# RWKV-style layer followed by a Mamba-style layer with routed experts

A Trainium2 kernel in raw Bass, and a series of changes to it. Each change is traced through the code, then its result is given.

The kernel takes the tokens in `G` groups of `N` columns and runs two layers over them, each as a software pipeline in which iteration `n` works on groups `f = n`, `m = n - 1` and `t = n - 2`. Every engine has its own program; those of the compute engines run the layers through `bodies` or `paired`, with the first and last iterations peeled and the middle in a `Fori` loop. The Tensor engine writes PSUM banks, the Scalar and Vector engines empty them into SBUF, where `tile` cuts each layer's buffers from one arena, and GpSimd takes a share of the SBUF-only work. Order between engines comes only from semaphores; outside the set-up their counts rise by a fixed number per group, so a wait there names a group and a step; waits made with `after` guard the reuse of a buffer.

## The inputs

The reference program's inputs, by name, type and shape:

~~~text
L0_attn_x: float32 [32, 256, 128]
L0_attn_time_decay: float32 [128, 1]
L0_attn_time_first: float32 [128, 1]
L0_attn_time_mix: float32 [1, 1, 128]
L0_attn_Wk: float32 [128, 128]
L0_attn_Wv: float32 [128, 128]
L0_attn_Wr: float32 [128, 128]
L0_attn_Wo: float32 [128, 128]
L0_ffn_k0: bool [256, 512]
L0_ffn_k1: bool [512, 512]
L0_ffn_k2: bool [512, 128]
L0_ffn_s0: float32 []
L0_ffn_s1: float32 []
L0_ffn_s2: float32 []
L1_attn_W_in: float32 [128, 512]
L1_attn_conv_w: float32 [256, 1, 4]
L1_attn_conv_b: float32 [256]
L1_attn_W_x: float32 [256, 288]
L1_attn_W_dt: float32 [16, 256]
L1_attn_b_dt: float32 [256]
L1_attn_W_out: float32 [256, 128]
L1_ffn_shared_up: float32 [2, 64, 128]
L1_ffn_shared_down: float32 [2, 128, 64]
L1_ffn_routed_up: float32 [16, 64, 128]
L1_ffn_routed_down: float32 [16, 128, 64]
L1_ffn_router_w: float32 [16, 128]
~~~

## The kernel

This version passes the check below. Parts that the changes do not touch are left out, as marked.

~~~python
from contextlib import ExitStack
import math
import concourse.bass as bass
from concourse import mybir
ALU = mybir.AluOpType
ACT = mybir.ActivationFunctionType
AX = mybir.AxisListType
F32 = mybir.dt.float32
F16 = mybir.dt.float16
BF16 = mybir.dt.bfloat16
U8 = mybir.dt.uint8
P = 128
EPS = 1e-5
ARENA = 25 * 1024
WK_EPS = 1e-9
K_CAP = 60.0
SP_CAP = 30.0
XS = 2.0 ** 11
W0S = 2.0 ** -4
W1S = 2.0 ** -9
FS = 4.0 * 2.0 ** 2
ZS = 2.0 ** -21
SEM_NAMES = """
x_loaded wq_loaded wa_loaded wk_loaded wb_loaded ident_ready const_ready rank_clear signs_ready chan_ready chain mix_ready w1_ready const_done
square_turned square_ready absmax_ready absmax_all scales_ready prep_turned prep_high prep_out prep_sbuf
bn_done
a_stat a_vareps a_rstd a_centred a_xn a_xnT a_prev a_xh a_xm a_xl a_k a_v a_r a_ek a_ekm a_kv a_scanK a_scanV
a_wkc a_kvc a_wk a_wkv a_thr a_sr a_ysr a_rec a_y a_z0 a_z1 a_hi0 a_hi1 a_lo0 a_relu a_low a_lo1 a_s a_f a_thf a_gp a_sg a_sgT a_x1
b_stat b_vareps b_rstd b_centred b_xn b_xnT b_xh b_xl b_xin b_res b_rout b_u0 b_conv b_xc b_xch b_xcl b_r
b_mx b_lg b_pe b_sum b_rs b_top b_fill b_rep b_gt b_gx b_gtT b_gate
b_up b_act b_actg b_actp b_down b_d b_xdt b_e b_em b_ln b_delta b_c b_cr b_z b_zh b_zl b_b b_bx b_scan b_y b_s b_g b_sg b_sgT b_out
stored
""".split()
def build(nc, A, out):
    B, T, C = A["L0_attn_x"].shape
    SEQ = 512 // T
    N = SEQ * T
    J = N // P
    G = B * T // N
    F = A["L0_ffn_k0"].shape[1]
    FC = F // P
    POOLED = 2
    DI = A["L1_attn_W_in"].shape[1] // 2
    IC = DI // P
    DS = A["L1_attn_W_dt"].shape[0]
    TAPS = A["L1_attn_conv_w"].shape[2]
    NR, E, _ = A["L1_ffn_routed_up"].shape
    NS = A["L1_ffn_shared_up"].shape[0]
    TOP_K = 4
    UC = (NS + NR) * E // P
    RC = NR * E // P
    assert G % 2 == 0
    GP = 3
    GV = RC - GP
    I_IN, I_UP, I_RW, I_WX, I_DT, I_CW, I_CB = range(7)
    NSC = 7
    XC_S, C_FAC, B_FAC, D_FAC = range(4)
    x_d = A["L0_attn_x"].rearrange("b t c -> (b t) c").rearrange("(g p j) c -> g p (j c)", p=P, j=J)
    out_d = out.rearrange("b t c -> (b t) c").rearrange("(g p j) c -> g p (j c)", p=P, j=J)
    with ExitStack() as ctx:
        def sb(name, shape, dt=F32):
            return ctx.enter_context(nc.sbuf_tensor(name, shape, dt))
        sem = {n: ctx.enter_context(nc.semaphore(n)) for n in SEM_NAMES}
        bank = [ctx.enter_context(nc.psum_tensor(f"bank{i}", [P, 512], F32)) for i in range(8)]
# ... lines 65 to 137 left out
        def tile(layer, shape, dt=F32):
            size = math.prod(shape[1:]) * (2 if dt in (F16, BF16) else 4) // 4
            flat = arena[0:shape[0], used[layer]:used[layer] + size]
            used[layer] += size
            flat = flat if dt == F32 else flat.bitcast(dt)
            names = "abcd"[:len(shape) - 1]
            if len(names) == 1:
                return flat
            return flat.rearrange(f"p ({' '.join(names)}) -> p {' '.join(names)}", **dict(zip(names, shape[1:])))
# ... lines 147 to 184 left out
        H = tile(1, [P, IC, N])
# ... lines 186 to 213 left out
        WQ_ALL, WA_ALL, WK_ALL, WB_ALL = (16 * len(w) for w in (loads_q, loads_a, loads_k, loads_b))
# ... lines 215 to 220 left out
        UB, NB = len(up_b), len(up_b) + len(dn_b)
# ... lines 222 to 228 left out
        def after(eng, semaphore, value):
            if not (isinstance(value, int) and value <= 0):
                eng.wait_ge(semaphore, value)
        def has(n):
            return not isinstance(n, int) or 0 <= n < G
        def at_most(n):
            return min(n, G) if isinstance(n, int) else n
        def bodies(eng, body, between={}):
            def peeled(n):
                body(n)
                if n in between:
                    between[n]()
            for n in range(3):
                peeled(n)
            with eng.Fori(3, G - 1) as n:
                body(n)
            for n in range(G - 1, G + 2):
                peeled(n)
        def paired(eng, body):
            for n in range(3):
                body(n, n % 2)
            with eng.Fori(0, (G - 4) // 2) as i:
                body(2 * i + 3, 1)
                body(2 * i + 4, 0)
            for n in range(G - 1, G + 2):
                body(n, n % 2)
        TAP_ORDER = ((0, 0), (0, 1), (1, 0), (0, 2), (1, 1), (1, 2))
        CONV_AT = {kt: i + 1 for i, kt in enumerate(TAP_ORDER)}
        CONV_DONE = [CONV_AT[k, TAPS - 2] for k in range(IC)]
        def xs_of(n):
            return x_all[:, bass.ds(n * N, N)]
        def seqs(ap):
            return ap.rearrange("p (s t) -> p s t", s=SEQ)
        @block.sync
        def _(sp):
            sp.dma_start(xs_of(0), x_d[0]).then_inc(sem["x_loaded"], 16)
            for dst, src in loads_q:
                sp.dma_start(dst, src).then_inc(sem["wq_loaded"], 16)
            sp.wait_ge(sem["x_loaded"], 16)
            sp.dma_start(xs_of(1), x_d[1]).then_inc(sem["x_loaded"], 16)
            sp.wait_ge(sem["rank_clear"], 2)
            for dst, src in loads_b:
                sp.dma_start(dst, src, allow_slow_non_contiguous=dst.shape[1] == IC).then_inc(sem["wb_loaded"], 16)
            with sp.Fori(2, G) as n:
                sp.wait_ge(sem["x_loaded"], n * 16)
                sp.dma_start(xs_of(n), x_d[bass.ds(n, 1)].rearrange("g p f -> (g p) f")).then_inc(sem["x_loaded"], 16)
            def store(n):
                sp.wait_ge(sem["b_out"], n + 1)
                dst = out_d[n] if isinstance(n, int) else out_d[bass.ds(n, 1)].rearrange("g p f -> (g p) f")
                sp.dma_start(dst, xs_of(n)).then_inc(sem["stored"], 16)
            for n in range(3):
                store(n)
            with sp.Fori(3, G) as n:
                store(n)
            sp.wait_ge(sem["stored"], 16 * G)
        @block.gpsimd
        def _(pool):
# ... lines 286 to 295 left out
            def normalise_step(n, ph, step):
                if step == 0:
                    pool.wait_ge(sem[ph + "stat"], n + 1)
                    g.tensor_tensor(ve[:, :], mv[:, :, 1], epsc[:, :], ALU.add).then_inc(sem[ph + "vareps"], 1)
                    pool.wait_ge(sem[ph + "vareps"], n + 1)
                    g.tensor_tensor(rstd[:, :], ve[:, :], neghalf[:, :], ALU.pow).then_inc(sem[ph + "rstd"], 1)
# ... lines 302 to 310 left out
            def normalise(n, ph):
                for step in range(3):
                    normalise_step(n, ph, step)
# ... lines 314 to 325 left out
            g.tensor_scalar(w1[:, :, :], k1_u[:, :, :], w1c[:, 0:1], w1c[:, 1:2], ALU.mult, ALU.add)
            g.tensor_scalar(w2[:, :, :], k2_u[:, :, :], 2.0, -1.0, ALU.mult, ALU.add).then_inc(sem["w1_ready"], 1)
            def layer0(n):
                f, m = n, n - 1
# ... lines 330 to 339 left out
                if has(f):
                    pool.wait_ge(sem["a_wkc"], f + 1)
                    pool.wait_ge(sem["a_scanK"], f + 1)
                    g.tensor_tensor(seqs(wk[:, :]), seqs(wkc[:, :]), Pk[:, :, 0:T], ALU.add).then_inc(sem["a_wk"], 1)
                    pool.wait_ge(sem["a_kvc"], f + 1)
                    pool.wait_ge(sem["a_scanV"], f + 1)
                    g.tensor_tensor(seqs(wkv[:, :]), seqs(kvc[:, :]), Pv[:, :, 0:T], ALU.add).then_inc(sem["a_wkv"], 1)
                    pool.wait_ge(sem["a_wkv"], f + 1)
                    pool.wait_ge(sem["a_sr"], f + 1)
                    g.tensor_tensor(ysr[:, :], wkv[:, :], sr[:, :], ALU.mult).then_inc(sem["a_ysr"], 1)
            def spread_of_rows(n):
                pool.wait_ge(sem["b_stat"], n + 1)
                g.tensor_tensor(ve[:, :], mv[:, :, 1], epsc[:, :], ALU.add).then_inc(sem["b_vareps"], 1)
                pool.wait_ge(sem["b_vareps"], n + 1)
                g.tensor_tensor(rstd[:, :], ve[:, :], neghalf[:, :], ALU.pow).then_inc(sem["b_rstd"], 1)
            def constants():
                pool.wait_ge(sem["absmax_ready"], NSC)
                g.partition_all_reduce(amax[:, :], amax[:, :], P, bass.bass_isa.ReduceOp.max).then_inc(sem["absmax_all"], 1)
            bodies(pool, layer0, {1: constants, G - 1: lambda: spread_of_rows(0)})
            def spread_gates(n):
                wide = [P, J, NR, P // NR]
                pool.wait_ge(sem["b_gt"], n + 1)
                pool.wait_ge(sem["b_rs"], n + 1)
                after(pool, sem["b_gtT"], n)
                g.tensor_tensor(gx[:, :, :, :], gt[:, :, :].unsqueeze(3).to_broadcast(wide),
                                rs[:, :].unsqueeze(2).unsqueeze(3).to_broadcast(wide), ALU.mult).then_inc(sem["b_gx"], 1)
            def layer1(n):
                f, m = n, n - 1
                if has(m):
                    for c in range(GP):
                        pool.wait_ge(sem["b_act"], UC * m + c + 2)
                        after(pool, sem["b_down"], UC * m)
                        pool.wait_ge(sem["b_gate"], m + 1)
                        g.tensor_tensor(prod[:, c, :], act[:, c + 1, :], gate[:, :], ALU.mult).then_inc(sem["b_actp"], 1)
                if has(f) and has(f + 1):
                    spread_of_rows(f + 1)
                if has(f):
                    spread_gates(f)
            bodies(pool, layer1)
        @block.scalar
        def _(actv):
            a = nc.scalar
            for dst, src in loads_a:
                actv.dma_start(dst, src).then_inc(sem["wa_loaded"], 16)
            actv.wait_ge(sem["wa_loaded"], WA_ALL)
            a.activation(sg_[:, :], scal[:, 0:2], ACT.Sign).then_inc(sem["signs_ready"], 1)
            a.activation(tch[:, 0:1], chan[:, 0:1], ACT.Exp).then_inc(sem["chan_ready"], 1)
            actv.wait_ge(sem["chan_ready"], 1)
            a.activation(tch[:, 1:2], tch[:, 0:1], ACT.Exp, scale=-1.0).then_inc(sem["chan_ready"], 1)
            a.activation(tch[:, 2:3], chan[:, 1:2], ACT.Exp).then_inc(sem["chan_ready"], 1)
            actv.wait_ge(sem["mix_ready"], 1)
            def high(layer, n, j):
                actv.wait_ge(sem[("a_z0", "a_z1")[layer]], FC * n + j + 1)
                if layer:
                    after(actv, sem["a_f"], n)
                src = b_Z[layer][j][:, :]
                if layer and j < POOLED:
                    after(actv, sem["a_low"], POOLED * n)
                    a.activation(relu[:, j, :], src, ACT.Relu).then_inc(sem["a_relu"], 1)
                    actv.wait_ge(sem["a_relu"], POOLED * n + j + 1)
                    src = relu[:, j, :]
                a.activation(hh[:, layer, j, :], src, ACT.Relu).then_inc(sem[("a_hi0", "a_hi1")[layer]], 1)
            def layer0(n):
                f, m = n, n - 1
                if has(f):
                    actv.wait_ge(sem["a_xnT"], f + 1)
                    after(actv, sem["a_xm"], f)
                    a.activation(prev[:, :, 1:T], seqs(b_T[:, :])[:, :, 0:T - 1], ACT.Copy,
                                 scale=tch[:, 3:4]).then_inc(sem["a_prev"], 1)
                    after(actv, sem["a_z0"], FC * f)
                    a.activation(xh[:, :], b_T[:, :], ACT.Copy, scale=XS).then_inc(sem["a_xh"], 1)
                if has(m):
                    high(1, m, 0)
                    high(1, m, 1)
                if has(f):
                    actv.wait_ge(sem["a_k"], f + 1)
                    after(actv, sem["a_ekm"], f)
                    a.activation(ek[:, :], b_K[:, :], ACT.Exp).then_inc(sem["a_ek"], 1)
                if has(m):
                    high(1, m, 2)
                if has(f):
                    actv.wait_ge(sem["a_ekm"], f + 1)
                    after(actv, sem["a_wk"], f)
                    a.activation(wkc[:, :], ekm[:, :], ACT.Copy, scale=tch[:, 2:3], bias=WK_EPS).then_inc(sem["a_wkc"], 1)
                if has(m):
                    high(1, m, 3)
                if has(f):
                    actv.wait_ge(sem["a_kv"], f + 1)
                    after(actv, sem["a_wkv"], f)
                    a.activation(kvc[:, :], kv[:, :], ACT.Copy, scale=tch[:, 2:3]).then_inc(sem["a_kvc"], 1)
                    actv.wait_ge(sem["a_r"], f + 1)
                    a.activation(thr[:, :], b_RX[:, :], ACT.Tanh, scale=0.5).then_inc(sem["a_thr"], 1)
                    high(0, f, 0)
                    actv.wait_ge(sem["a_thr"], f + 1)
                    after(actv, sem["a_ysr"], f)
                    a.activation(sr[:, :], thr[:, :], ACT.Copy, scale=0.5, bias=0.5).then_inc(sem["a_sr"], 1)
                    high(0, f, 1)
                    high(0, f, 2)
                    high(0, f, 3)
                if has(m):
                    actv.wait_ge(sem["a_f"], m + 1)
                    after(actv, sem["a_gp"], m)
                    if isinstance(m, int) and m == 0:
                        actv.wait_ge(sem["const_done"], 1)
                    a.activation(thf[:, :], b_F[:, :], ACT.Tanh, scale=c3[:, 2:3]).then_inc(sem["a_thf"], 1)
            def weights():
                turned_high(0)
                actv.wait_ge(sem["scales_ready"], 1)
                for i in range(UB):
# ... lines 449 to 452 left out
                    if i == UB - 1:
                        last = a.activation(rwH[:, :], (b_K, b_V)[i % 2][:, w:w + NR], ACT.Copy, scale=wsc[:, I_RW:I_RW + 1])
                    last.then_inc(sem["prep_high"], 1)
            def turned_high(n, par=0, ps=q_T):
                actv.wait_ge(sem["b_xnT"], n + 1)
                after(actv, sem["b_up"], UC * (n - 1))
                a.activation((xh, xh_)[par][:, :], ps[:, :], ACT.Copy, scale=XS).then_inc(sem["b_xh"], 1)
            bodies(actv, layer0, {G: weights})
            GELU_SET, EXP_SET, SILU_SET = "gelu_and_others", "natural_log_exp_and_others", "silu_and_others"
            def layer1(n, par):
                f, m, t = n, n - 1, n - 2
                def gates_out():
                    actv.wait_ge(sem["b_gtT"], f + 1)
                    after(actv, sem["b_actg"], GV * f)
                    after(actv, sem["b_actp"], GP * f)
                    a.activation(gate[:, :], q_Q[:, :], ACT.Copy).then_inc(sem["b_gate"], 1)
                def ffn_silu():
                    actv.wait_ge(sem["b_down"], UC * (t + 1))
                    after(actv, sem["b_sg"], t)
                    a.activation(gp[:, :], q_F[:, :], ACT.Silu).then_inc(sem["b_g"], 1)
                def conv_input(k):
                    actv.wait_ge(sem["b_xin"], IC * f + k + 1)
                    after(actv, sem["b_conv"], IC * f * (TAPS - 1))
                    after(actv, sem["b_xc"], IC * f)
                    a.activation(u[:, k, :], q_U[k][:, :], ACT.Identity, scale=cws[:, k, TAPS - 1:TAPS],
                                 bias=cb[:, k:k + 1]).then_inc(sem["b_u0"], 1)
                def res_silu(k):
                    actv.wait_ge(sem["b_res"], IC * f + k + 1)
                    if has(t):
                        actv.wait_ge(sem["b_cr"], IC * t + k + 1)
                    a.activation(r[:, par, k, :], (q_T, q_S)[k][:, :], ACT.Silu,
                                 scale=xinv[:, I_IN:I_IN + 1]).then_inc(sem["b_r"], 1)
                def high_z():
                    actv.wait_ge(sem["b_z"], m + 1)
                    after(actv, sem["b_b"], m)
                    a.activation(z[:, :], q_D[0][:, :], ACT.Copy, scale=ZS).then_inc(sem["b_zh"], 1)
                def step_size(k):
                    actv.wait_ge(sem["b_d"], IC * m + k + 1)
                    after(actv, sem["b_delta"], IC * m)
                    a.activation(xdt[:, k, :], q_D[1 - k][:, :], ACT.Identity, scale=fac[:, D_FAC:D_FAC + 1],
                                 bias=bdt[:, k:k + 1]).then_inc(sem["b_xdt"], 1)
                def conv_silu(k):
                    actv.wait_ge(sem["b_conv"], IC * f * (TAPS - 1) + CONV_DONE[k])
                    if has(t):
                        actv.wait_ge(sem["b_bx"], IC * t + IC)
                    a.activation(xc[:, par, k, :], u[:, k, :], ACT.Silu).then_inc(sem["b_xc"], 1)
                def exponential(k):
                    actv.wait_ge(sem["b_xdt"], IC * m + k + 1)
                    a.activation(e_[:, k, :], xdt[:, k, :], ACT.Exp).then_inc(sem["b_e"], 1)
                def logarithm(k):
                    actv.wait_ge(sem["b_em"], IC * m + k + 1)
                    a.activation(e_[:, k, :], e_[:, k, :], ACT.Ln, bias=1.0).then_inc(sem["b_ln"], 1)
                def high_xc(k):
                    actv.wait_ge(sem["b_xc"], IC * f + k + 1)
                    after(actv, sem["b_c"], IC * f)
                    a.activation(xch[:, k, :], xc[:, par, k, :], ACT.Copy, scale=fac[:, XC_S:XC_S + 1]).then_inc(sem["b_xch"], 1)
                def gelu(c):
                    actv.wait_ge(sem["b_up"], UC * f + c + 1)
                    if has(m):
                        if c > GP:
                            actv.wait_ge(sem["b_actg"], GV * m + c - GP)
                        elif c:
                            actv.wait_ge(sem["b_actp"], GP * m + c)
                        else:
                            actv.wait_ge(sem["b_down"], UC * m + 1)
                    a.activation(act[:, c, :], q_U[(c + 1) % 2][:, :], ACT.Gelu, scale=xinv[:, I_UP:I_UP + 1]).then_inc(sem["b_act"], 1)
                if has(t):
                    ffn_silu()
                if has(m):
                    high_z()
                if has(f):
                    conv_input(0)
# ... lines 525 to 539 left out
                if has(f):
                    actv.wait_ge(sem["b_lg"], f + 1)
                    after(actv, sem["b_gt"], f)
                    a.activation(pe_[:, :, 0:NR], lg[:, :, :], ACT.Exp, scale=xinv[:, I_RW:I_RW + 1]).then_inc(sem["b_pe"], 1)
                    high_xc(0)
                if has(m):
# ... lines 546 to 561 left out
        def _(dve):
            v = nc.vector
            steps = [0]
            def link(ins):
                steps[0] += 1
                ins.then_inc(sem["chain"], 1)
                dve.wait_ge(sem["chain"], steps[0])
            def row_stats(n):
                for j in range(J):
                    last = v.bn_stats(st[:, j, :], x_all[:, bass.ds(n * N + j * P, P)])
                last.then_inc(sem["bn_done"], 1)
            def row_moments(ready):
                for j in range(J):
                    last = v.bn_aggr(mv[:, j, :], st[:, j, :])
                last.then_inc(ready, 1)
# ... lines 577 to 580 left out
            def links(*instructions):
                for ins in instructions:
                    steps[0] += 1
                    ins.then_inc(sem["chain"], 1)
                dve.wait_ge(sem["chain"], steps[0])
            dve.wait_ge(sem["wa_loaded"], WA_ALL)
            v.tensor_scalar(tch[:, 3:4], chan[:, 2:3], -1.0, 1.0, ALU.mult, ALU.add).then_inc(sem["mix_ready"], 1)
            dve.wait_ge(sem["signs_ready"], 1)
            v.tensor_scalar(w1c[:, 0:1], sg_[:, 1:2], 2.0 * W1S, None, ALU.mult)
            v.tensor_scalar(w1c[:, 1:2], sg_[:, 1:2], -W1S, None, ALU.mult).then_inc(sem["w1_ready"], 1)
            dve.wait_ge(sem["wq_loaded"], WQ_ALL)
            links(v.tensor_scalar(w0c[:, :], sg_[:, 0:1], 2.0 * W0S, None, ALU.mult),
# ... lines 593 to 600 left out
            links(v.scalar_tensor_tensor(c3[:, 1:2], c3[:, 0:1], FS, scal[:, 2:3], ALU.mult, ALU.mult),
                  v.tensor_scalar(dec[:, 0:P], ones[:, :], tch[:, 1:2], None, ALU.mult),
                  v.tensor_scalar(dec[:, P:T], ones[:, 0:T - P], tch[:, 1:2], None, ALU.mult))
            v.tensor_scalar(c3[:, 2:3], c3[:, 1:2], 0.5, None, ALU.mult).then_inc(sem["const_done"], 1)
            def low(layer, n, j):
                dve.wait_ge(sem[("a_hi0", "a_hi1")[layer]], FC * n + j + 1)
                v.scalar_tensor_tensor(hl[:, layer, j, :], b_Z[layer][j][:, :], 0.0, hh[:, layer, j, :],
                                       ALU.max, ALU.subtract).then_inc(sem[("a_lo0", "a_lo1")[layer]], 1)
            def layer0(n):
                f, m, t = n, n - 1, n - 2
                ahead = has(f) and has(f + 1)
                if has(f):
                    dve.wait_ge(sem["a_xh"], f + 1)
                    after(dve, sem["a_r"], f)
                    v.scalar_tensor_tensor(xm[:, :], b_T[:, :], chan[:, 2:3], prev[:, :, :].rearrange("p s t -> p (s t)"),
                                           ALU.mult, ALU.add).then_inc(sem["a_xm"], 1)
                    if ahead:
                        dve.wait_ge(sem["x_loaded"], f * 16 + 32)
# ... lines 619 to 629 left out
                if has(t):
                    dve.wait_ge(sem["a_sgT"], t + 1)
                    v.tensor_tensor(xs_of(t), xs_of(t), b_RX[:, :], ALU.add).then_inc(sem["a_x1"], 1)
                if has(f):
                    dve.wait_ge(sem["a_ek"], f + 1)
                    after(dve, sem["a_wkc"], f)
                    v.tensor_scalar(ekm[:, :], ek[:, :], math.exp(K_CAP), None, ALU.min).then_inc(sem["a_ekm"], 1)
                    dve.wait_ge(sem["a_ekm"], f + 1)
                    dve.wait_ge(sem["a_v"], f + 1)
# ... lines 639 to 662 left out
                if has(m):
                    dve.wait_ge(sem["a_thf"], m + 1)
                    after(dve, sem["a_sg"], m)
                    v.scalar_tensor_tensor(gp[:, :], thf[:, :], 1.0, b_F[:, :], ALU.add, ALU.mult).then_inc(sem["a_gp"], 1)
                    dve.wait_ge(sem["a_gp"], m + 1)
                    dve.wait_ge(sem["a_s"], m + 1)
                    after(dve, sem["a_sgT"], m)
                    v.scalar_tensor_tensor(sg[:, :], b_S[:, :], c3[:, 2:3], gp[:, :], ALU.mult, ALU.mult).then_inc(sem["a_sg"], 1)
            def magnitudes():
                flat = "p a b -> p (a b)"
                dve.wait_ge(sem["wb_loaded"], WB_ALL)
                dve.wait_ge(sem["const_ready"], 9)
                for i, w in ((I_IN, w_in[:, :]), (I_UP, up_n[:, :, :].rearrange(flat)), (I_RW, rw_n[:, :]),
                             (I_WX, wx[:, :, :].rearrange(flat)), (I_DT, wdt[:, :]),
                             (I_CW, cw[:, :, :].rearrange(flat)), (I_CB, cb[:, :])):
                    v.tensor_reduce(amax[0:w.shape[0], i:i + 1], w, AX.X, ALU.max,
                                    apply_absolute_value=True).then_inc(sem["absmax_ready"], 1)
            def col(t, i):
                return t[:, i:i + 1]
# ... lines 682 to 684 left out
                def pow2_of(dst, src):
                    return v.tensor_scalar(dst.bitcast(mybir.dt.int32), src.bitcast(mybir.dt.int32), 0x7F800000,
                                           None, ALU.bitwise_and)
# ... lines 688 to 712 left out
                def halves(high, low, src, factor):
                    link(v.tensor_scalar(high, src, factor, None, ALU.mult))
                    return v.scalar_tensor_tensor(low, src, factor, high, ALU.mult, ALU.subtract)
# ... lines 716 to 750 left out
            def turned_low(n, par=0, ps=q_T):
                dve.wait_ge(sem["b_xh"], n + 1)
                after(dve, sem["b_up"], UC * (n - 1))
                v.scalar_tensor_tensor((xl, xl_)[par][:, :], ps[:, :], XS, (xh, xh_)[par][:, :], ALU.mult, ALU.subtract).then_inc(sem["b_xl"], 1)
            def normalised(n):
                dve.wait_ge(sem["b_rstd"], n + 1)
                after(dve, sem["b_xnT"], n)
                for j in range(J):
                    last = v.tensor_scalar(xn[:, j, :], x_all[:, bass.ds(n * N + j * P, P)], mv[:, j, 0:1],
                                           rstd[:, j:j + 1], ALU.subtract, ALU.mult)
                last.then_inc(sem["b_xn"], 1)
            bodies(dve, layer0, {0: magnitudes, 2: scales, G - 1: matrices, G: turned_matrices})
            def top_four(n):
                dve.wait_ge(sem["b_pe"], n + 1)
                v.reduce_sum(sm[:, :], pe_[:, :, 0:NR], AX.X).then_inc(sem["b_sum"], 1)
                for j in range(J):
                    last = v.max(top[:, j, :], pe_[:, j, 0:NR])
                last.then_inc(sem["b_top"], 1)
                dve.wait_ge(sem["b_top"], n + 1)
                v.memset(top[:, :, TOP_K:], -1.0).then_inc(sem["b_fill"], 1)
                dve.wait_ge(sem["b_sum"], n + 1)
                dve.wait_ge(sem["b_fill"], n + 1)
                v.reciprocal(rs[:, :], sm[:, :]).then_inc(sem["b_rs"], 1)
                for j in range(J):
                    last = v.match_replace(rep[:, j, :], top[:, j, :], pe_[:, j, :], 0.0)
                last.then_inc(sem["b_rep"], 1)
            def gates(n):
                dve.wait_ge(sem["b_rep"], n + 1)
                v.tensor_tensor(gt[:, :, :], pe_[:, :, 0:NR], rep[:, :, 0:NR], ALU.subtract).then_inc(sem["b_gt"], 1)
            def conv(n, k, t):
                if t == 0:
                    dve.wait_ge(sem["b_u0"], IC * n + k + 1)
                else:
                    dve.wait_ge(sem["b_conv"], IC * n * (TAPS - 1) + CONV_AT[k, t - 1])
                back = TAPS - 1 - t
                uk = seqs(u[:, k, :])[:, :, back:]
                v.scalar_tensor_tensor(uk, seqs(q_U[k][:, :])[:, :, 0:T - back], cws[:, k, t:t + 1], uk, ALU.mult, ALU.add)\
                    .then_inc(sem["b_conv"], 1)
            def layer1(n, par):
                f, m, t = n, n - 1, n - 2
                ahead = has(f) and has(f + 1)
                def gated(c):
                    dve.wait_ge(sem["b_act"], UC * m + c + 2)
                    after(dve, sem["b_down"], UC * m)
                    dve.wait_ge(sem["b_gate"], m + 1)
                    v.tensor_tensor(prod[:, c, :], act[:, c + 1, :], gate[:, :],
                                    ALU.mult).then_inc(sem["b_actg"], 1)
                def low_z():
                    dve.wait_ge(sem["b_zh"], m + 1)
                    v.scalar_tensor_tensor(z[32:64, :], q_D[0][32:64, :], ZS, z[32:64, :], ALU.mult,
                                           ALU.subtract).then_inc(sem["b_zl"], 1)
                def cap(k):
                    dve.wait_ge(sem["b_e"], IC * m + k + 1)
                    v.tensor_scalar(e_[:, k, :], e_[:, k, :], math.exp(SP_CAP), None, ALU.min).then_inc(sem["b_em"], 1)
                def softplus(k):
                    dve.wait_ge(sem["b_ln"], IC * m + k + 1)
                    v.tensor_tensor(delta[:, k, :], xdt[:, k, :], e_[:, k, :], ALU.max).then_inc(sem["b_delta"], 1)
                def output_weight(k):
                    dve.wait_ge(sem["b_c"], IC * m + k + 1)
                    dve.wait_ge(sem["b_r"], IC * m + k + 1)
                    after(dve, sem["b_y"], IC * m)
                    v.scalar_tensor_tensor(cr[:, k, :], q_D[1 - k][:, :], fac[:, C_FAC:C_FAC + 1], r[:, 1 - par, k, :],
                                           ALU.mult, ALU.mult).then_inc(sem["b_cr"], 1)
                def low_xc(k):
                    dve.wait_ge(sem["b_xch"], IC * f + k + 1)
                    v.scalar_tensor_tensor(xcl[:, k, :], xc[:, par, k, :], fac[:, XC_S:XC_S + 1], xch[:, k, :],
                                           ALU.mult, ALU.subtract).then_inc(sem["b_xcl"], 1)
                def scan_input(k):
                    v.scalar_tensor_tensor(bx[:, k, :], q_T[:, :], fac[:, B_FAC:B_FAC + 1], xc[:, 1 - par, k, :],
                                           ALU.mult, ALU.mult).then_inc(sem["b_bx"], 1)
                def state(k):
                    dve.wait_ge(sem["b_bx"], IC * m + k + 1)
                    dve.wait_ge(sem["b_delta"], IC * m + k + 1)
                    after(dve, sem["b_y"], IC * m)
                    for s in range(SEQ):
                        w = slice(s * T, (s + 1) * T)
                        last = v.tensor_tensor_scan(H[:, k, w], delta[:, k, w], bx[:, k, w], 0.0, ALU.mult, ALU.add)
                    last.then_inc(sem["b_scan"], 1)
                def output(k):
                    dve.wait_ge(sem["b_cr"], IC * m + k + 1)
                    dve.wait_ge(sem["b_scan"], IC * m + k + 1)
                    after(dve, sem["b_s"], m)
                    v.tensor_tensor(yb[:, k, :], H[:, k, :], cr[:, k, :], ALU.mult).then_inc(sem["b_y"], 1)
                if ahead:
                    if isinstance(f, int) and f == G - 2:
                        dve.wait_ge(sem["a_x1"], G)
                    row_stats(f + 1)
                if has(t):
                    dve.wait_ge(sem["b_g"], t + 1)
                    dve.wait_ge(sem["b_s"], t + 1)
                    after(dve, sem["b_sgT"], t)
                    v.tensor_tensor(sg[:, :], q_S[:, :], gp[:, :], ALU.mult).then_inc(sem["b_sg"], 1)
                if has(m):
                    low_z()
                if has(f):
# ... lines 846 to 848 left out
                    dve.wait_ge(sem["b_rout"], f + 1)
                    v.tensor_reduce(mx[:, :], lp, AX.X, ALU.max).then_inc(sem["b_mx"], 1)
                if ahead:
                    row_moments(sem["b_stat"])
                if has(f):
                    dve.wait_ge(sem["b_mx"], f + 1)
                    after(dve, sem["b_pe"], f)
                    v.tensor_tensor(lg[:, :, :], lp, mx[:, :].unsqueeze(2).to_broadcast([P, J, NR]),
                                    ALU.subtract).then_inc(sem["b_lg"], 1)
                if has(f):
                    for k, tap in TAP_ORDER[:3]:
                        conv(f, k, tap)
                if has(f):
                    for k, tap in TAP_ORDER[3:]:
                        conv(f, k, tap)
                if ahead:
                    normalised(f + 1)
                if has(m):
                    gated(GP)
                    gated(GP + 1)
                    output_weight(0)
                    gated(GP + 2)
                    cap(0)
                    cap(1)
                    output_weight(1)
                if has(f):
                    top_four(f)
                    gates(f)
                if has(t):
                    dve.wait_ge(sem["b_sgT"], t + 1)
                    v.tensor_tensor(xs_of(t), xs_of(t), q_Q[:, :], ALU.add).then_inc(sem["b_out"], 1)
                if has(m):
                    dve.wait_ge(sem["b_b"], m + 1)
                    scan_input(0)
                    scan_input(1)
                    gated(GP + 3)
                    gated(GP + 4)
                    softplus(0)
                    softplus(1)
                    state(0)
                    state(1)
                    output(0)
                    output(1)
                if has(f):
                    low_xc(0)
                    low_xc(1)
                if ahead:
                    turned_low(f + 1, 1 - par, q_D[1])
            paired(dve, layer1)
        @block.tensor
        def _(pe):
            def mm(ps, lhsT, rhs, start=True, stop=True):
                return nc.tensor.matmul(ps, lhsT, rhs, start=start, stop=stop)
            def split3(ps, wh, wl, h, l):
                mm(ps, wh, h, True, False)
                mm(ps, wh, l, False, False)
                return mm(ps, wl, h, False, True)
            def turn_rows(ps):
                for j in range(J):
                    last = nc.tensor.transpose(ps[:, j::J], xn[:, j, :], ident[:, :])
                return last
            def turn_back(ps):
                for j in range(J):
                    last = nc.tensor.transpose(ps[:, j * P:(j + 1) * P], sg[:, j::J], ident[:, :])
                return last
# ... lines 914 to 920 left out
                def hidden0(j):
                    if j < 2:
                        pe.wait_ge(sem[("a_ek", "a_kv")[j]], f + 1)
                    elif has(m):
                        pe.wait_ge(sem["a_lo1"], (FC - POOLED) * m + j - POOLED + 1)
                    mm(b_Z[0][j][:, :], w0[:, j * P:(j + 1) * P], xh[:, :], True, False)
                    mm(b_Z[0][j][:, :], w0[:, j * P:(j + 1) * P], xl[:, :], False, True).then_inc(sem["a_z0"], 1)
                def hidden1(j):
                    if j < 2:
                        pe.wait_ge(sem["a_lo0"], FC * m + FC)
                    else:
                        pe.wait_ge(sem["a_relu"], POOLED * m + j - 1)
                    for k in range(FC):
                        w = w1[:, k, j * P:(j + 1) * P]
                        mm(b_Z[1][j][:, :], w, hh[:, 0, k, :], k == 0, False)
                        last = mm(b_Z[1][j][:, :], w, hl[:, 0, k, :], False, k == FC - 1)
                    last.then_inc(sem["a_z1"], 1)
# ... lines 938 to 998 left out
            def xc_product(ps, wh, wl, i):
                w = slice(i * P, (i + 1) * P)
                for k in range(IC):
                    mm(ps[:, :], wh[:, k, w], xch[:, k, :], k == 0, False)
                    mm(ps[:, :], wh[:, k, w], xcl[:, k, :], False, False)
                    last = mm(ps[:, :], wl[:, k, w], xch[:, k, :], False, k == IC - 1)
                return last
            def layer1(n, par):
                f, m, t = n, n - 1, n - 2
                XH, XL = (xh, xh_)[par], (xl, xl_)[par]
                def product_in(ps, i):
                    w = slice(i * P, (i + 1) * P)
                    return split3(ps[:, :], w_inH[:, w], w_inL[:, w], XH[:, :], XL[:, :])
                def conv_in(i):
                    if has(m):
                        pe.wait_ge(sem["b_act"], UC * m + UC - 1 + i)
                    product_in(q_U[i], i).then_inc(sem["b_xin"], 1)
                def residual_in(i):
                    if i == 0:
                        after(pe, sem["b_bx"], IC * m)
                    elif has(t):
                        pe.wait_ge(sem["b_sg"], t + 1)
                    product_in((q_T, q_S)[i], IC + i).then_inc(sem["b_res"], 1)
                def low_rank():
                    after(pe, sem["b_cr"], IC * m)
                    for k in range(IC):
                        mm(q_D[0][:, :], s1W[:, k, :], xch[:, k, :], k == 0, False)
                        last = mm(q_D[0][:, :], s1W[:, k, :], xcl[:, k, :], False, k == IC - 1)
                    last.then_inc(sem["b_z"], 1)
                def steps(i):
                    pe.wait_ge(sem["b_zl"], m + 1)
                    mm(q_D[1 - i][:, :], s2W[:, i * P:(i + 1) * P], z[:, :]).then_inc(sem["b_d"], 1)
                def output_weights(i):
                    pe.wait_ge(sem["b_xdt"], IC * m + i + 1)
                    xc_product(q_D[1 - i], wcH, wcL, i).then_inc(sem["b_c"], 1)
                def expert_in(c):
                    if c >= 2:
                        pe.wait_ge(sem["b_act"], UC * f + c - 1)
                    else:
                        pe.wait_ge(sem["b_conv"], IC * f * (TAPS - 1) + CONV_DONE[1 - c])
                    w = slice(c * P, (c + 1) * P)
                    split3(q_U[(c + 1) % 2][:, :], upH[:, w], upL[:, w], XH[:, :], XL[:, :]).then_inc(sem["b_up"], 1)
                def expert_out(c):
                    if c > GP:
                        pe.wait_ge(sem["b_actg"], GV * m + c - GP)
                    elif c:
                        pe.wait_ge(sem["b_actp"], GP * m + c)
                    else:
                        pe.wait_ge(sem["b_act"], UC * m + 1)
                        after(pe, sem["b_g"], m)
                    h = prod[:, c - 1, :] if c else act[:, 0, :]
                    mm(q_F[:, :], dnT[:, c * P:(c + 1) * P], h, c == 0, c == UC - 1).then_inc(sem["b_down"], 1)
                def gates_turned():
                    pe.wait_ge(sem["b_gx"], f + 1)
                    pe.wait_ge(sem["b_lg"], f + 1)
                    if has(t):
                        pe.wait_ge(sem["b_out"], t + 1)
                    for j in range(J):
                        last = nc.tensor.transpose(q_Q[:, j::J], gx[:, j, :, :].rearrange("p r i -> p (r i)"), ident[:, :])
                    last.then_inc(sem["b_gtT"], 1)
# ... lines 1059 to 1065 left out
                    after(pe, sem["b_gate"], f)
                    for j in range(J):
                        ps = q_Q[:, j * NR:(j + 1) * NR]
                        mm(ps, XH[:, j::J], rwH[:, :], True, False)
                        mm(ps, XL[:, j::J], rwH[:, :], False, False)
                        last = mm(ps, XH[:, j::J], rwL[:, :], False, True)
                    last.then_inc(sem["b_rout"], 1)
                if has(f):
                    residual_in(0)
                if has(m):
                    steps(0)
                    steps(1)
                if has(f):
                    residual_in(1)
                if has(t):
                    pe.wait_ge(sem["b_sg"], t + 1)
                    if has(f):
                        pe.wait_ge(sem["b_lg"], f + 1)
                    elif has(m):
                        pe.wait_ge(sem["b_gate"], m + 1)
                    else:
                        pe.wait_ge(sem["b_out"], t)
                    turn_back(q_Q).then_inc(sem["b_sgT"], 1)
                if has(m):
                    expert_out(0)
                    expert_out(1)
                    output_weights(0)
                    output_weights(1)
                    if has(f):
                        pe.wait_ge(sem["b_r"], IC * f + 1)
                    else:
                        pe.wait_ge(sem["b_bx"], IC * m)
                    mm(q_T[:, :], s2B[:, :], z[:, :]).then_inc(sem["b_b"], 1)
                    expert_out(2)
                    expert_out(3)
# ... lines 1101 to 1104 left out
                for c in range(2, UC):
# ... lines 1106 to 1111 left out
                    if has(f) and has(f + 1) and c == 4:
                        pe.wait_ge(sem["b_xn"], f + 2)
                        after(pe, sem["b_cr"], IC * (m + 1))
                        turn_rows(q_D[1]).then_inc(sem["b_xnT"], 1)
                if has(m):
                    pe.wait_ge(sem["b_y"], IC * m + IC)
                    if has(f):
                        pe.wait_ge(sem["b_r"], IC * f + IC)
                    for k in range(IC):
                        last = mm(q_S[:, :], w_out[:, k, :], yb[:, k, :], k == 0, k == IC - 1)
                    last.then_inc(sem["b_s"], 1)
            pe.wait_ge(sem["a_x1"], G)
            pe.wait_ge(sem["prep_out"], NB)
            pe.wait_ge(sem["prep_sbuf"], 1)
            paired(pe, layer1)
_INS = ["L0_attn_x", "L0_attn_time_decay", "L0_attn_time_first", "L0_attn_time_mix", "L0_attn_Wk", "L0_attn_Wv",
# ... lines 1128 to 1131 left out
def kernel(**inputs):
# ... lines 1133 to 1138 left out
    for name in _INS:
# ... lines 1140 to 1143 left out
        args[name] = nc.dram_tensor(f"in_{name}", a.shape, _mybir.dt.from_np(a.dtype), kind="ExternalInput").ap()
    out = nc.dram_tensor("out_0", inputs["L0_attn_x"].shape, F32, kind="ExternalOutput").ap()
# ... lines 1146 to 1149 left out
~~~

## The check

Each version is built for the chip and then run in the instruction-level simulator with its race detector on. The run must end, and the outputs must be finite and agree with the reference within bounds. A version can fail by a data race (a PSUM bank conflict among them), a semaphore race, a deadlock, NaN or inf, wrong values, a read of memory that it has not written, or a refusal by the build. The simulator fills memory that was never written with NaN and refuses most reads of bytes that still belong to an earlier tile.

## Change 1, to the kernel above

~~~diff
--- before.py
+++ after.py
@@ -366,7 +366,7 @@
             def layer1(n):
                 f, m = n, n - 1
                 if has(m):
-                    for c in range(GP):
+                    for c in range(GV, RC):
                         pool.wait_ge(sem["b_act"], UC * m + c + 2)
                         after(pool, sem["b_down"], UC * m)
                         pool.wait_ge(sem["b_gate"], m + 1)
@@ -375,6 +375,12 @@
                     spread_of_rows(f + 1)
                 if has(f):
                     spread_gates(f)
+                if has(m):
+                    for k in range(IC):
+                        pool.wait_ge(sem["b_cr"], IC * m + k + 1)
+                        pool.wait_ge(sem["b_scan"], IC * m + k + 1)
+                        after(pool, sem["b_s"], m)
+                        g.tensor_tensor(yb[:, k, :], H[:, k, :], cr[:, k, :], ALU.mult).then_inc(sem["b_y"], 1)
             bodies(pool, layer1)
         @block.scalar
         def _(actv):
@@ -509,10 +515,10 @@
                 def gelu(c):
                     actv.wait_ge(sem["b_up"], UC * f + c + 1)
                     if has(m):
-                        if c > GP:
-                            actv.wait_ge(sem["b_actg"], GV * m + c - GP)
+                        if c > GV:
+                            actv.wait_ge(sem["b_actp"], GP * m + c - GV)
                         elif c:
-                            actv.wait_ge(sem["b_actp"], GP * m + c)
+                            actv.wait_ge(sem["b_actg"], GV * m + c)
                         else:
                             actv.wait_ge(sem["b_down"], UC * m + 1)
                     a.activation(act[:, c, :], q_U[(c + 1) % 2][:, :], ACT.Gelu, scale=xinv[:, I_UP:I_UP + 1]).then_inc(sem["b_act"], 1)
@@ -826,11 +832,6 @@
                         w = slice(s * T, (s + 1) * T)
                         last = v.tensor_tensor_scan(H[:, k, w], delta[:, k, w], bx[:, k, w], 0.0, ALU.mult, ALU.add)
                     last.then_inc(sem["b_scan"], 1)
-                def output(k):
-                    dve.wait_ge(sem["b_cr"], IC * m + k + 1)
-                    dve.wait_ge(sem["b_scan"], IC * m + k + 1)
-                    after(dve, sem["b_s"], m)
-                    v.tensor_tensor(yb[:, k, :], H[:, k, :], cr[:, k, :], ALU.mult).then_inc(sem["b_y"], 1)
                 if ahead:
                     if isinstance(f, int) and f == G - 2:
                         dve.wait_ge(sem["a_x1"], G)
@@ -855,6 +856,8 @@
                     after(dve, sem["b_pe"], f)
                     v.tensor_tensor(lg[:, :, :], lp, mx[:, :].unsqueeze(2).to_broadcast([P, J, NR]),
                                     ALU.subtract).then_inc(sem["b_lg"], 1)
+                if has(m):
+                    gated(0)
                 if has(f):
                     for k, tap in TAP_ORDER[:3]:
                         conv(f, k, tap)
@@ -864,10 +867,10 @@
                 if ahead:
                     normalised(f + 1)
                 if has(m):
-                    gated(GP)
-                    gated(GP + 1)
+                    gated(1)
+                    gated(2)
                     output_weight(0)
-                    gated(GP + 2)
+                    gated(3)
                     cap(0)
                     cap(1)
                     output_weight(1)
@@ -878,17 +881,14 @@
                     dve.wait_ge(sem["b_sgT"], t + 1)
                     v.tensor_tensor(xs_of(t), xs_of(t), q_Q[:, :], ALU.add).then_inc(sem["b_out"], 1)
                 if has(m):
+                    gated(4)
                     dve.wait_ge(sem["b_b"], m + 1)
                     scan_input(0)
                     scan_input(1)
-                    gated(GP + 3)
-                    gated(GP + 4)
                     softplus(0)
                     softplus(1)
                     state(0)
                     state(1)
-                    output(0)
-                    output(1)
                 if has(f):
                     low_xc(0)
                     low_xc(1)
@@ -1039,10 +1039,10 @@
                     w = slice(c * P, (c + 1) * P)
                     split3(q_U[(c + 1) % 2][:, :], upH[:, w], upL[:, w], XH[:, :], XL[:, :]).then_inc(sem["b_up"], 1)
                 def expert_out(c):
-                    if c > GP:
-                        pe.wait_ge(sem["b_actg"], GV * m + c - GP)
+                    if c > GV:
+                        pe.wait_ge(sem["b_actp"], GP * m + c - GV)
                     elif c:
-                        pe.wait_ge(sem["b_actp"], GP * m + c)
+                        pe.wait_ge(sem["b_actg"], GV * m + c)
                     else:
                         pe.wait_ge(sem["b_act"], UC * m + 1)
                         after(pe, sem["b_g"], m)
@@ -1072,10 +1072,6 @@
                     last.then_inc(sem["b_rout"], 1)
                 if has(f):
                     residual_in(0)
-                if has(m):
-                    steps(0)
-                    steps(1)
-                if has(f):
                     residual_in(1)
                 if has(t):
                     pe.wait_ge(sem["b_sg"], t + 1)
@@ -1088,6 +1084,8 @@
                     turn_back(q_Q).then_inc(sem["b_sgT"], 1)
                 if has(m):
                     expert_out(0)
+                    steps(0)
+                    steps(1)
                     expert_out(1)
                     output_weights(0)
                     output_weights(1)
~~~

The change swaps which gated products GpSimd and the Vector engine compute, moves the `yb` product to GpSimd and issues `steps` later. Two things are to be checked: whether each wait on `b_actg` and `b_actp` counts the product that its reader needs, and whether the `yb` product on GpSimd gets its inputs and releases `H` and `cr` without any engine waiting in a circle.

The kernel's five calls `gated(GP)` to `gated(GP + 4)` give `GV = 5`, so `RC = 8`. Now `gated(0)` to `gated(4)` raise `b_actg` in that order, and GpSimd's `range(GV, RC)` makes products 5, 6 and 7. `expert_out(c)` reads product `c - 1`: for `c` from 1 to 5 it waits for `5m + c` on `b_actg`, for 6 to 8 for `3m + c - 5` on `b_actp`. `gelu(c)` overwrites `act[:, c, :]`, the input of product `c - 1`, behind the same values. Each wait counts the right product.

The `yb` product waits for `b_cr` and `b_scan` of this iteration and for `b_s` at `m`, from the previous one. `spread_gates(f)`, ahead of it, needs `b_gt`, raised before `state`. The Vector engine's waits on GpSimd are `b_rstd`, raised earlier by `spread_of_rows(f + 1)`, and `b_y` at `IC * m`, which belongs to the previous group and guards `H` and `cr`. `expert_out(1)`, ahead of `output_weights`, needs `gated(0)`, which precedes `output_weight(0)`. `steps` needs `low_z`, earlier still. No circle closes.

Verdict: it passes the check.

Result: the version passed the check.

## Change 2, on top of change 1

~~~diff
--- before.py
+++ after.py
@@ -881,10 +881,11 @@
                     dve.wait_ge(sem["b_sgT"], t + 1)
                     v.tensor_tensor(xs_of(t), xs_of(t), q_Q[:, :], ALU.add).then_inc(sem["b_out"], 1)
                 if has(m):
-                    gated(4)
                     dve.wait_ge(sem["b_b"], m + 1)
                     scan_input(0)
                     scan_input(1)
+                    gated(GP + 3)
+                    gated(GP + 4)
                     softplus(0)
                     softplus(1)
                     state(0)
~~~

The change replaces `gated(4)` ahead of the wait on `b_b` with `gated(GP + 3)` and `gated(GP + 4)` after `scan_input`. Two things are to be checked: whether every slice of `prod` is written exactly once per group by the Vector engine and GpSimd together, and whether `b_actg` rises by `GV` per group, as its waits in `gelu` and `expert_out` assume.

With `GP = 3`, the new calls are `gated(6)` and `gated(7)`. The version it starts from has five calls, `gated(0)` to `gated(4)`, matching `GV = 5`, and GpSimd's `range(GV, RC)` covers 5, 6 and 7. After the diff the Vector engine writes slices 0, 1, 2, 3, 6 and 7. Slices 6 and 7 are written twice per group, and `prod[:, 4, :]` has lost its writer.

`b_actg` therefore rises by 6 per group. In group 0, `expert_out(1)` to `expert_out(4)` wait for counts 1 to 4, which `gated(0)` to `gated(3)` supply correctly. `expert_out(5)` waits for count 5. The fifth increment comes from `gated(6)`, so the wait passes and the matmul takes `prod[:, 4, :]` as its moving operand, a slice that no instruction of layer 1 has written.

The surplus count is a second fault: in group 1, `expert_out(1)` waits for 6, which `gated(7)` of group 0 already gives. The Tensor engine reaches group 1 one iteration later, so the read of slice 4 comes first.

Verdict: it reads memory that it has not written, or goes out of bounds.

Result: the version read memory that it had not written, or went out of bounds.

~~~text
RuntimeError: Attempt to read data for sbuf tensor arena (id: 77) accessed memory that's uninitialized
~~~

## Change 3, on top of change 1

~~~diff
--- before.py
+++ after.py
@@ -1072,6 +1072,10 @@
                     last.then_inc(sem["b_rout"], 1)
                 if has(f):
                     residual_in(0)
+                if has(m):
+                    steps(0)
+                    steps(1)
+                if has(f):
                     residual_in(1)
                 if has(t):
                     pe.wait_ge(sem["b_sg"], t + 1)
@@ -1084,8 +1088,6 @@
                     turn_back(q_Q).then_inc(sem["b_sgT"], 1)
                 if has(m):
                     expert_out(0)
-                    steps(0)
-                    steps(1)
                     expert_out(1)
                     output_weights(0)
                     output_weights(1)
~~~

The change issues `steps(0)` and `steps(1)` between `residual_in(0)` and `residual_in(1)` instead of after `expert_out(0)`. Two things are to be checked: whether the wait on `b_zl` in `steps` can be met without any matmul that the tensor queue issues later, and whether all earlier readers of `q_D[0]` and `q_D[1]` have finished when `steps` overwrites them.

The move puts `residual_in(1)`, `turn_back(q_Q)` and `expert_out(0)` behind `steps`; the other matmuls keep their side. `b_zl` comes from `low_z`, which waits for `b_zh` from `high_z`, which waits for `b_z` and for `b_b` at `m`. Ahead of `high_z` stands `ffn_silu`, with `b_down` at `UC * (t + 1)`, that is `UC * m`; ahead of `low_z` stands the `sg` product, with `b_g`, `b_s` at `t + 1` and `b_sgT` at `t`. The three moved pieces raise `b_res`, `b_sgT` to `t + 1` and `b_down` to `UC * m + 1`, counts that this chain does not ask for. The wait can be met without them.

`steps(1)` overwrites `q_D[0]`, read by `high_z` and `low_z`; `low_z` follows `b_zh`, so `b_zl` ends both, and `output_weight(1)` of the iteration before, which also reads that bank, stands ahead of `low_z` on the Vector queue. `steps(0)` overwrites `q_D[1]`, read one iteration earlier by `output_weight(0)` and by `turned_low`, which waits for `b_xh` from `turned_high`. `low_z` stands behind them on the Vector queue, strict FIFO by the Trainium skill's page "PSUM — Partial Sum Buffer", so `b_zl` covers these reads too.

Verdict: it passes the check.

Result: the version passed the check.
